# A change to a kernel

A Trainium2 kernel in Tile for eight cores. Each change is traced through the code before it is run; then its result is given, and at the end why.

## The inputs

From the reference program:

~~~python
kernel_name = 'mk_audio_tower_d1_tok_audfeat2048_r4_898000'
~~~

The reference program's inputs, by name, type and shape, before any split over the cores:

~~~text
x: bfloat16 [64, 750, 1]
L0_tok_W: bfloat16 [512, 128]
L0_tok_b: bfloat16 [512]
L0_attn_Wq: bfloat16 [512, 2048]
L0_attn_bq: bfloat16 [2048]
L0_attn_Wk: bfloat16 [512, 2048]
L0_attn_bk: bfloat16 [2048]
L0_attn_Wv: bfloat16 [512, 2048]
L0_attn_bv: bfloat16 [2048]
L0_attn_Wo: bfloat16 [2048, 512]
L0_attn_bo: bfloat16 [512]
L0_ffn_gate_w: bfloat16 [2816, 512]
L0_ffn_down_w: bfloat16 [512, 1408]
L0_ffn_gate_norm_w: bfloat16 [512]
L0_ffn_down_norm_w: bfloat16 [1408]
~~~

## The kernel

This version passes the check below.

~~~python
import concourse.bass as bass
from concourse import mybir
from concourse.libnrt import CoreAddress
from concourse.replica_groups import get_dma_mask_from_physical, logical_to_physical_core_id
BF = mybir.dt.bfloat16
F16 = mybir.dt.float16
F32 = mybir.dt.float32
ALU = mybir.AluOpType
ACT = mybir.ActivationFunctionType
AX = mybir.AxisListType
AXES = ("core_a", "core_b", "hbm")
NB = 8
T = 10
D = 512
H = 16
INTER = 1408
GC = 352
DC = 64
NEG = -1.0e30
SCALE = 1.0 / (128.0 ** 0.5)
M16 = 1536.0
M32 = 12582912.0
EPS = 1e-5
def input_shard_spec():
    return {
        "x": (AXES, None, None),
        "L0_attn_Wq": (None, AXES),
        "L0_attn_Wk": (None, AXES),
        "L0_attn_Wv": (None, AXES),
        "L0_attn_bv": (AXES,),
        "L0_attn_Wo": (AXES, None),
        "L0_ffn_gate_w": (AXES, None),
        "L0_ffn_down_w": (AXES, None),
    }
def kernel(tc, ins, outs):
    nc = tc.nc
    ET = mybir.EngineType
    with (
        tc.sbuf_pool(name="sb", bufs=1) as sb,
        tc.psum_pool(name="pf", bufs=1) as pf,
        tc.psum_pool(name="ps", bufs=4) as ps,
        tc.manual_schedule(engines={ET.PE, ET.Activation, ET.DVE, ET.Pool, ET.SP}),
    ):
        body(tc, nc, ins, outs, sb, pf, ps)
def body(tc, nc, ins, outs, sb, pf, ps):
    vec, act, pe, pool = nc.vector, nc.scalar, nc.tensor, nc.gpsimd
    out = outs[0].rearrange("b t d -> (b t) d")
    def bank(shape, dt=F32):
        return ps.tile(shape, dt, name="bank", tag="bank")
    def tile(shape, dt, name):
        return sb.tile(shape, dt, name=name)
    def row(name):
        return ins[name].rearrange("(o n) -> o n", o=1)
    def mm(o, lhsT, rhs, start, stop=True):
        pe.matmul(o, lhsT, rhs, start=start, stop=stop, skip_group_check=True)
    x8 = tile([NB, 750], BF, "x8")
    W = tile([128, 4, 128], BF, "W")
    bcol = tile([128, 4], BF, "bcol")
    bb = tile([2, 512], BF, "bb")
    wq = tile([128, 4, 256], BF, "wq")
    wk = tile([128, 4, 256], BF, "wk")
    gw = tile([128, 3, 512], BF, "gw")
    dwa = tile([64, 4, 256], BF, "dwa")
    dwb = tile([64, 4, 96], BF, "dwb")
    wv = tile([128, 4, 256], BF, "wv")
    wo = tile([128, 2, 512], BF, "wo")
    cbq = tile([128, 8, 256], BF, "cbq")
    cbk = tile([128, 8, 256], BF, "cbk")
    cv4 = tile([128, 2, 4], BF, "cv4")
    nc.vector.memset(cv4[:], 0.0)
    g1 = tile([96, 512], BF, "g1")
    g2a = tile([4, 256], BF, "g2a")
    g2m = tile([1, 4, 96], BF, "g2m")
    ld = nc.sync.dma_start
    act.dma_start(out=wq[:], in_=ins["L0_attn_Wq"].rearrange("(c d) n -> d c n", d=128))
    ld(out=W[:], in_=ins["L0_tok_W"].rearrange("(c d) p -> d c p", d=128))
    act.dma_start(out=bb[0:1, :], in_=row("L0_tok_b"))
    ld(out=x8[:], in_=ins["x"].rearrange("b s o -> b (s o)"))
    ld(out=bcol[:], in_=ins["L0_tok_b"].rearrange("(c d) -> d c", d=128))
    ld(out=gw[:, 0:2, :], in_=ins["L0_ffn_gate_w"][0:256, :].rearrange("(c d) n -> d c n", c=2))
    ld(out=gw[0:96, 2, :], in_=ins["L0_ffn_gate_w"][256:352, :])
    for t, n in ((wk, "L0_attn_Wk"), (wv, "L0_attn_Wv")):
        for c in range(2):
            sel = slice(2 * c, 2 * c + 2)
            ld(out=t[:, sel, :], in_=ins[n].rearrange("(c d) n -> d c n", c=4)[:, sel, :])
    ld(out=cv4[:].rearrange("p h j -> p (h j)")[:, 1:8:6], in_=ins["L0_attn_bv"].rearrange("(h d) -> d h", d=128))
    ld(out=bb[1:2, :], in_=row("L0_attn_bo"))
    act.preload_act_table(ACT.Exp)
    fillsrc = tile([128, 512], BF, "fillsrc")
    vec.memset(fillsrc[:], 0.0)
    mean_w = tile([128, 128], BF, "mean_w")
    vec.memset(mean_w[:], 1.0 / 512.0)
    ones = tile([2, 128], BF, "ones")
    vec.memset(ones[:], 1.0)
    ones32 = tile([128, 128], F32, "ones32")
    vec.memset(ones32[:], 1.0)
    wsum = tile([128, 4], F32, "wsum")
    vec.memset(wsum[:], 0.0)
    PT96 = tile([128, 3, 32], BF, "PT96")
    vec.memset(PT96[:], 0.0)
    PT80 = tile([128, 96], BF, "PT80")
    vec.memset(PT80[:], 0.0)
    st2 = tile([96, 2], F32, "st2")
    vec.memset(st2[:], 1.0)
    m16 = tile([128, 1], F32, "m16")
    vec.memset(m16[:], M16)
    nm16 = tile([128, 1], F32, "nm16")
    vec.memset(nm16[:], -M16)
    UT = [tile([128, 4, 96], BF, "UT%d" % i) for i in range(4)]
    for u in UT:
        vec.memset(u[:, :, 90:96], 0.0)
    wT = tile([32, 96], BF, "wT")
    vec.memset(wT[:, 90:96], 0.0)
    R2 = tile([128, 90], BF, "R2")
    st2b = tile([96, 4, 32], BF, "st2b")
    vec.memset(st2b[:], 0.0)
    irep = tile([96, 32], F32, "irep")
    Pblk = tile([96, 3, 128], BF, "Pblk")
    vec.memset(Pblk[:], 0.0)
    onesb = tile([128, 1], BF, "onesb")
    vec.memset(onesb[:], 1.0)
    ident = tile([128, 128], BF, "ident")
    pool.memset(ident[:], 1.0)
    pool.affine_select(out=ident[:], in_=ident[:], pattern=[[-1, 128]], compare_op=ALU.is_equal,
                       fill=0.0, base=0, channel_multiplier=1)
    dTp = pf.tile([128, 11, DC], BF, name="dTp")
    LB = [pf.tile([128, 512], F32, name="LB%d" % i) for i in range(2)]
    L = [b[0:96, 0:256].rearrange("p (h t) -> p h t", h=8) for b in LB]
    h2f = pf.tile([128, 512], F32, name="h2")
    h2 = h2f[0:96, :]
    H = [h2f[0:96, 0:256], LB[0][0:96, 256:512]]
    def warm(b, n):
        for _ in range(n):
            mm(b[0:96, 0:256], mean_w[:, 0:96], fillsrc[:, 0:256], True)
    Mq = tile([128, 256], BF, "Mq")
    Mk = tile([128, 256], BF, "Mk")
    cqrow = tile([128, 256], BF, "cqrow")
    ckrow = tile([128, 256], BF, "ckrow")
    Mqall = tile([128, 8, 256], BF, "Mqall")
    Mkall = tile([128, 8, 256], BF, "Mkall")
    wsgall = tile([128, 8, 3], F32, "wsgall")
    wsdall = tile([128, 8, 1], F32, "wsdall")
    Mvo = [tile([128, 512], BF, "Mvo%d" % i) for i in range(2)]
    Mvoall = [tile([128, 8, n], BF, "Mvoall%d" % i) for i, n in enumerate((512, 256, 256))]
    E4 = tile([4, 512], BF, "E4")
    Eall = tile([32, 512], BF, "Eall")
    gT = [tile([128, 4, n], BF, "gT%d" % i) for i, n in enumerate((256, 96))]
    gall = [tile([128, 8, 4, 256], BF, "gall0"), tile([128, 4, 8, 96], BF, "gall1")]
    dT = tile([128, 11, DC], BF, "dT")
    dall = tile([128, 8, 11, DC], BF, "dall")
    finall = [tile([80, 8, n], BF, "finall%d" % i) for i, n in enumerate((256, 256))]
    shared = [Mqall[:], Mkall[:], cbq[0:97:32], cbk[0:97:32], wsgall[:], wsdall[:], Mvoall[0][:], Mvoall[1][:], Mvoall[2][:], Eall[:],
              gall[0][:], gall[1][:], dall[:], finall[0][:], finall[1][:]]
    with tc.collective(replica_groups=[list(range(8))], shared_outs=shared, sems=len(shared)) as cc:
        used = []
        def gather(dst, src, pat="R p f -> S p R f"):
            i = len(used)
            used.append(i)
            inc = cc.remote_dma_broadcast_einops(dst, src, remote_sem=cc.sems[i], repeat=pat)
            return lambda: cc.wait_inc(cc.sems[i], inc, acquire=[dst])
        ld(out=cbq[1:98:32], in_=ins["L0_attn_bq"].rearrange("(o r n) -> o r n", o=1, r=8).to_broadcast([4, 8, 256]))
        ld(out=cbk[1:98:32], in_=ins["L0_attn_bk"].rearrange("(o r n) -> o r n", o=1, r=8).to_broadcast([4, 8, 256]))
        phalf = tile([128, 1], F32, "phalf")
        pool.memset(phalf[:], 0.5)
        mhalf = tile([128, 1], F32, "mhalf")
        pool.memset(mhalf[:], -0.5)
        mone = tile([128, 1], F32, "mone")
        pool.memset(mone[:], -1.0)
        w32 = tile([96, 8, 2, 2], BF, "w32")
        pool.memset(w32[:], 1.0)
        ident16 = tile([128, 128], F16, "ident16")
        pool.tensor_copy(ident16[:], ident[:])
        identf = tile([96, 96], F32, "identf")
        pool.tensor_copy(identf[:], ident[0:96, 0:96])
        repl = tile([32, 3, 32], BF, "repl")
        pool.tensor_copy(repl[:], ident[0:32, 0:32].unsqueeze(1).to_broadcast([32, 3, 32]))
        mask0 = tile([32, 32], BF, "mask0")
        pool.memset(mask0[:], NEG)
        for k in range(T):
            pool.affine_select(out=mask0[:], in_=mask0[:], pattern=[[-1, 32]], compare_op=ALU.not_equal,
                               fill=0.0, base=-3 * k, channel_multiplier=1)
        maskh = tile([32, 8, 32], BF, "maskh")
        pool.tensor_copy(maskh[:], mask0[:].unsqueeze(1).to_broadcast([32, 8, 32]))
        warm(h2, 8)
        mps = bank([128, 128])
        for c in range(4):
            mm(mps[:], mean_w[:], W[:, c, :], c == 0, c == 3)
        Wc = tile([128, 4, 129], BF, "Wc")
        for c in range(2):
            sel = slice(2 * c, 2 * c + 2)
            vec.tensor_tensor(out=Wc[:, sel, 0:128], in0=W[:, sel, :], in1=mps[:].unsqueeze(1).to_broadcast([128, 2, 128]),
                              op=ALU.subtract)
        wtp = bank([128, 4, 128], BF)
        for c in range(4):
            pe.transpose(wtp[:, c, :], W[:, c, :], ident[:])
        WT = tile([128, 512], BF, "WT")
        act.copy(WT[:], wtp[:].rearrange("p c d -> p (c d)"))
        xt = bank([128, T, NB], BF)
        for n in range(T):
            pe.transpose(xt[:, n, :], x8[:, 64 * n:64 * n + 128], ident[0:NB, 0:NB])
        vec.tensor_copy(PT96[:, 0:2, 0:30].rearrange("p g (n b) -> p g n b", b=3),
                        xt[:, :, 0:6].rearrange("p n (g b) -> p g n b", g=2))
        vec.tensor_copy(PT96[:, 2, 0:30].rearrange("p (n b) -> p n b", b=3)[:, :, 0:2], xt[:, :, 6:8])
        act.copy(PT80[:, 0:80].rearrange("p (b n) -> p n b", b=NB), xt[:])
        mq = bank([128, 256])
        for c in range(4):
            mm(mq[:], Wc[:, c, 0:128], wq[:, c, :], c == 0, c == 3)
        mpb = LB[1][:, 0:1]
        for c in range(4):
            mm(mpb, mean_w[:], bcol[:, c:c + 1], c == 0, c == 3)
        act.copy(Mq[:], mq[:])
        wait_Mq = gather(Mqall[:], Mq[:])
        mm(h2, PT96[:].rearrange("p g t -> p (g t)"), WT[:], True, False)
        mm(h2, ones[0:1, 0:96], bb[0:1, :], False)
        def w_abs(r):
            vec.tensor_reduce(out=wsum[:, r:r + 1], in_=gw[:, r, :], axis=AX.X, op=ALU.add, apply_absolute_value=True)
        w_abs(0)
        vec.tensor_tensor(out=Wc[:, :, 128], in0=bcol[:], in1=mpb.to_broadcast([128, 4]), op=ALU.subtract)
        st = tile([96, 6], F32, "st")
        vec.bn_stats(out=st[:], in_=h2)
        mv1 = tile([96, 2], F32, "mv1")
        vec.bn_aggr(out=mv1[:], in_=st[:])
        vec.tensor_scalar(out=mv1[:, 1:2], in0=mv1[:, 1:2], scalar1=EPS, scalar2=None, op0=ALU.add)
        rstd = st2[:, 0:1]
        mk = bank([128, 256])
        for c in range(4):
            mm(mk[:], Wc[:, c, 0:128], wk[:, c, :], c == 0, c == 3)
        act.copy(Mk[:], mk[:])
        wait_Mk = gather(Mkall[:], Mk[:])
        pool.tensor_tensor(out=st2[:, 0:1], in0=mv1[:, 1:2], in1=mhalf[0:96, :], op=ALU.pow)
        w_abs(1)
        cqp = bank([128, 256])
        for c in range(4):
            mm(cqp[:], Wc[:, c, 128:129].to_broadcast([128, 128]), wq[:, c, :], c == 0)
        act.copy(cqrow[:], cqp[:])
        wait_cq = gather(cbq[0:97:32], cqrow[0:97:32])
        mvT = tile([128, 2, 128], BF, "mvT")
        def mv_mm(h):
            mv = bank([128, 129])
            for c in range(4):
                mm(mv[:], wv[:, c, 128 * h:128 * h + 128], Wc[:, c, :], c == 0, c == 3)
            act.copy(mvT[:, h, :], mv[:, 0:128])
            act.copy(cv4[:, h, 2 * h:2 * h + 1], mv[:, 128:129])
        mv_mm(0)
        mv_mm(1)
        ptok = bank([96, 128], BF)
        pe.transpose(ptok[:], PT96[:].rearrange("p g t -> p (g t)"), ident[:])
        ckp = bank([128, 256])
        for c in range(4):
            mm(ckp[:], Wc[:, c, 128:129].to_broadcast([128, 128]), wk[:, c, :], c == 0)
        act.copy(ckrow[:], ckp[:])
        Pn = tile([96, 128], BF, "Pn")
        vec.tensor_scalar(out=Pn[:], in0=ptok[:], scalar1=rstd, scalar2=None, op0=ALU.mult)
        pool.tensor_copy(wo[0:96, 0, 0:1], Pn[:, 0:1])
        for h in range(2):
            ld(out=wo[:, h, :], in_=ins["L0_attn_Wo"][128 * h:128 * h + 128, :])
        wait_ck = gather(cbk[0:97:32], ckrow[0:97:32])
        gabs = tile([96, 512], BF, "gabs")
        act.activation(out=gabs[:], in_=gw[0:96, 2, :], func=ACT.Abs, accum_out=wsum[0:96, 2:3])
        wait_wsg = gather(wsgall[:], wsum[:, 0:3])
        pool.memset(dwa[:, 0, 0:1], 0.0)
        pool.memset(dwb[:, 0, 0:1], 0.0)
        dwd = ins["L0_ffn_down_w"].rearrange("p (r n) -> p r n", r=4)
        ld(out=dwa[:], in_=dwd[:, :, 0:256])
        ld(out=dwb[:], in_=dwd[:, :, 256:352])
        ld(out=g1[:], in_=row("L0_ffn_gate_norm_w").to_broadcast([96, 512]))
        g2d = ins["L0_ffn_down_norm_w"].rearrange("(r n) -> r n", r=4)
        ld(out=g2a[:], in_=g2d[:, 0:256])
        ld(out=g2m[:], in_=g2d[:, 256:352].unsqueeze(0))
        bones = tile([96, 3, 32], BF, "bones")
        pool.memset(bones[:], 1.0)
        pool.affine_select(out=bones[:], in_=bones[:], pattern=[[-32, 3], [0, 32]], compare_op=ALU.is_ge,
                           fill=0.0, base=0, channel_multiplier=1)
        pool.affine_select(out=bones[:], in_=bones[:], pattern=[[32, 3], [0, 32]], compare_op=ALU.is_ge,
                           fill=0.0, base=31, channel_multiplier=-1)
        pool.memset(finall[0][:, 1:8, :], 0.0)
        vec.tensor_copy(st2b[:, :, 0:2], st2[:].unsqueeze(1).to_broadcast([96, 4, 2]))
        pnp = bank([128, 96], BF)
        pe.transpose(pnp[:], Pn[:], ident[0:96, 0:96])
        PnT = tile([128, 90], BF, "PnT")
        vec.tensor_copy(PnT[:].rearrange("p (g t) -> p g t", g=3), pnp[:].rearrange("p (g t) -> p g t", g=3)[:, :, 0:30])
        r2p = bank([128, 96], BF)
        pe.transpose(r2p[:], st2b[:].rearrange("p q j -> p (q j)"), ident[0:96, 0:96])
        vec.tensor_copy(R2[:].rearrange("p (g t) -> p g t", g=3), r2p[:].rearrange("p (g t) -> p g t", g=3)[:, :, 0:30])
        vec.tensor_reduce(out=irep[:], in_=ident[0:96, 0:96].rearrange("p (g j) -> p j g", g=3), axis=AX.X, op=ALU.add)
        dg = tile([96, 32], BF, "dg")
        vec.tensor_scalar(out=dg[:], in0=irep[:], scalar1=rstd, scalar2=None, op0=ALU.mult)
        for g in range(3):
            vec.tensor_copy(Pblk[32 * g:32 * g + 32, g, :], Pn[32 * g:32 * g + 32, :])
        def mean_abs(wait, allt, n, name, P, sp):
            wait()
            k = allt.shape[1] * allt.shape[2]
            sp = sp[:, 0:k]
            pe.matmul(sp, ones32[:, 0:P], allt[:].rearrange("p r j -> p (r j)"), start=True, stop=True, skip_group_check=True)
            junk = tile([P, k], F32, name + "j")
            m = tile([P, 1], F32, name + "m")
            act.activation(out=junk[:], in_=sp, func=ACT.Identity, scale=1.0 / n, accum_out=m[:])
            inv = tile([P, 1], F32, name + "i")
            pool.tensor_scalar(out=m[:], in0=m[:], scalar1=EPS, scalar2=None, op0=ALU.max)
            pool.tensor_tensor(out=inv[:], in0=m[:], in1=mone[0:P, :], op=ALU.pow)
            return m, inv
        warm(LB[0], 2)
        wait_Mq()
        Q = tile([128, 3, 160, 3], BF, "Q")
        K = tile([128, 2, 8, 90], BF, "K")
        Qv = Q[:].rearrange("p g (n k) b -> p k (g n) b", k=16)
        qb = [bank([128, 4, 90]) for _ in range(4)]
        for blk in range(16):
            mm(qb[blk // 4][:, blk % 4, :], Mqall[:, blk // 2, 128 * (blk % 2):128 * (blk % 2) + 128], PnT[:], blk % 4 == 0, False)
        wait_cq()
        for k in range(4):
            for b4 in range(4):
                r, o = 2 * b4 + k // 2, 128 * (k % 2)
                mm(qb[b4][:, k, :], cbq[32 * b4:32 * b4 + 2, r, o:o + 128], R2[32 * b4:32 * b4 + 2, :], False)
        for b4 in range(4):
            src = qb[b4][:].rearrange("p k (m b) -> p k m b", b=3)
            (vec.tensor_copy, act.copy)[b4 % 2](Qv[:, 4 * b4:4 * b4 + 4], src)
        wait_Mk()
        kb = [b[:, 0:360].rearrange("p (k n) -> p k n", k=4) for b in (LB[0], LB[1], h2f)] + [bank([128, 4, 90])]
        for b4 in range(4):
            for k in range(4):
                mm(kb[b4][:, k, :], Mkall[:, 4 * (b4 % 2) + k, 128 * (b4 // 2):128 * (b4 // 2) + 128], PnT[:], k == 0, False)
        wait_ck()
        for k in range(4):
            for b4 in range(4):
                mm(kb[b4][:, k, :], cbk[32 * b4:32 * b4 + 2, 4 * (b4 % 2) + k, 128 * (b4 // 2):128 * (b4 // 2) + 128],
                   R2[32 * b4:32 * b4 + 2, :], False)
        def k_ev(b4, e):
            e(K[:, b4 // 2, 4 * (b4 % 2):4 * (b4 % 2) + 4, :], kb[b4][:])
        k_ev(0, vec.tensor_copy)
        k_ev(1, act.copy)
        wait_Mvo, mvb = [], []
        def mvo(h):
            b = bank([128, 512])
            mm(b[:], mvT[:, h, :], wo[:, h, :], True)
            mvb.append(b)
        def mvo_ev(h):
            act.copy(Mvo[h][:], mvb[h][:])
        def mvo_ag(k):
            src = Mvo[0][:] if k == 0 else Mvo[1][:, 256 * (k - 1):256 * k]
            wait_Mvo.append(gather(Mvoall[k][:], src))
        mvo(0)
        mvo_ev(0)
        mvo_ag(0)
        k_ev(2, vec.tensor_copy)
        k_ev(3, act.copy)
        wmg, wig = mean_abs(wait_wsg, wsgall, 2.0 * INTER * D, "g", 128, bank([128, 512]))
        gq = tile([128, 3, 512], F16, "gq")
        def blk(a, b, k):
            if k < 8:
                return a[:, k % 4, 128 * (k // 4):128 * (k // 4) + 128]
            return b.rearrange("p r n -> p (r n)")[:, 128 * (k - 8):128 * (k - 8) + 128]
        for i in range(2):
            if i:
                for kc in range(11):
                    pe.transpose(dTp[:, kc, :], blk(dwa[:], dwb[:], kc), ident[0:64, 0:64])
            mm(L[i], repl[:].rearrange("p g j -> p (g j)"), maskh[:], True, False)
            for r in range(8):
                h = 2 * r + i
                for g in range(3):
                    mm(L[i][32 * g:32 * g + 30, r, 0:30], Q[:, g, h * T:h * T + T, :].rearrange("p t b -> p (t b)"),
                       K[:, i, r, 30 * g:30 * g + 30], False)
        mx = tile([96, 2, 8], F32, "mx")
        Ds = [tile([96, 4, 32], F32, "Ds%d" % i) for i in range(4)]
        Ex = [tile([96, 4, 32], BF, "Ex%d" % i) for i in range(4)]
        sm = tile([96, 2, 8], F32, "sm")
        A = [tile([96, 4, 32], BF, "A%d" % i) for i in range(4)]
        AT = [tile([96, 4, 32], BF, "AT%d" % i) for i in range(4)]
        wtmp = tile([96, 2, 8, 32], F32, "wtmp")
        wred = tile([96, 2, 8], F32, "wred")
        rbc = tile([96, 32], BF, "rbc")
        ub = [None] * 4
        wait_g = [None, None]
        vt, ac = vec.tensor_copy, act.copy
        def sl(ch):
            return ch // 2, slice(4 * (ch % 2), 4 * (ch % 2) + 4)
        def s_exp(ch):
            i, s = sl(ch)
            vec.tensor_reduce(out=mx[:, i, s], in_=L[i][:, s, :], axis=AX.X, op=ALU.max)
            vec.tensor_tensor(out=Ds[ch][:], in0=L[i][:, s, :], in1=mx[:, i, s].unsqueeze(2).to_broadcast([96, 4, 32]), op=ALU.subtract)
            act.activation(out=Ex[ch][:], in_=Ds[ch][:], func=ACT.Exp, scale=SCALE)
        def s_norm(ch):
            i, s = sl(ch)
            vec.tensor_reduce(out=sm[:, i, s], in_=Ex[ch][:], axis=AX.X, op=ALU.add)
            vec.reciprocal(out=sm[:, i, s], in_=sm[:, i, s])
            (pool if ch < 3 else vec).tensor_tensor(out=A[ch][:], in0=Ex[ch][:], op=ALU.mult,
                                                    in1=sm[:, i, s].unsqueeze(2).to_broadcast([96, 4, 32]))
        def s_t(ch):
            vec.transpose(out=AT[ch][:].rearrange("p h t -> p (h t)"), in_=A[ch][:].rearrange("p h t -> p (h t)"))
        def s_w(ch):
            i, s = sl(ch)
            pool.tensor_tensor(out=wtmp[:, i, s], in0=A[ch][:], in1=rbc[:].unsqueeze(1).to_broadcast([96, 4, 32]), op=ALU.mult)
        def u_mm(ch):
            ub[ch] = bank([128, 3, 4, 30])
            for g in range(3):
                mm(ub[ch][:, g], Pblk[:, g, :], AT[ch][:, :, 0:30].rearrange("p h (n b) -> p h b n", b=3), g == 0)
        def u_ev(ch, parts):
            lo = 0
            for e, n in parts:
                e(UT[ch][:, lo:lo + n, 0:90].rearrange("p h (g j) -> p h g j", g=3),
                  ub[ch][:, :, lo:lo + n, :].rearrange("p g h j -> p h g j"))
                lo += n
        def o_mm(ch, ks=range(4), half=None):
            i, s = sl(ch)
            for k in ks:
                if half is None:
                    for j in range(2):
                        mm(H[j], UT[ch][:, k, :], Mvoall[0][:, s.start + k, 256 * j:256 * j + 256], False, False)
                else:
                    mm(H[half], UT[ch][:, k, :], Mvoall[1 + half][:, s.start + k, :], False, False)
        def w_red(i):
            vec.tensor_reduce(out=wred[:, i], in_=wtmp[:, i], axis=AX.X, op=ALU.add)
            vec.tensor_copy(w32[:, :, i, 0], wred[:, i, :])
        gtp = [None, None]
        def gate_t(j):
            gtp[j] = bank([128, 4, (256, 96)[j]], F16)
            for kc in range(4):
                for b in range(2):
                    if j == 0:
                        pe.transpose(gtp[0][:, kc, 128 * b:128 * b + 128], gq[:, b, kc * 128:kc * 128 + 128], ident16[:])
                    elif b == 0:
                        pe.transpose(gtp[1][:, kc, :], gq[0:96, 2, kc * 128:kc * 128 + 128], ident16[0:96, 0:96])
        def gate_ev(j):
            act.activation(out=gT[j][:], in_=gtp[j][:], func=ACT.Sign, bias=nm16[:])
        def gate_ag(j):
            wait_g[j] = gather(gall[j][:], gT[j][:], ("R p c f -> S p R c f", "R p c f -> S p c R f")[j])
        def gate_q(lo, n, P=128):
            pool.tensor_scalar(out=gq[0:P, lo:lo + n, :], in0=gw[0:P, lo:lo + n, :], scalar1=wig[0:P, :], scalar2=M16,
                               op0=ALU.mult, op1=ALU.add)
        gate_q(0, 1)
        s_exp(0)
        mvo(1)
        e4 = bank([4, 512])
        for h in range(2):
            mm(e4[:], cv4[:, h, :], wo[:, h, :], h == 0, h == 1)
        fb = bank([128, 512])
        rbp = fb[0:96, 0:32]
        mm(rbp, bones[:].rearrange("p g j -> p (g j)"), dg[:], True)
        s_exp(1)
        mvo_ev(1)
        for j in range(2):
            js = slice(256 * j, 256 * j + 256)
            mm(H[j], PT80[:], WT[:, js], True, False)
            mm(H[j], ones[:, 0:96], bb[:, js], False, False)
        s_norm(0)
        gate_q(1, 1)
        mvo_ag(1)
        mvo_ag(2)
        s_exp(2)
        act.copy(rbc[:], rbp)
        act.copy(E4[:], e4[:])
        s_t(0)
        s_norm(1)
        wait_E = gather(Eall[:], E4[:], "R p f -> S (R p) f")
        gate_q(2, 1, 96)
        u_mm(0)
        u_ev(0, [(ac, 4)])
        gate_t(0)
        s_exp(3)
        s_t(1)
        s_norm(2)
        s_w(0)
        u_mm(1)
        u_ev(1, [(ac, 4)])
        gate_ev(0)
        wait_Mvo[0]()
        o_mm(0)
        dabs = tile([128, 11, DC], BF, "dabs")
        act.activation(out=dabs[:], in_=dTp[:], func=ACT.Abs, accum_out=wsum[:, 3:4])
        s_norm(3)
        s_t(2)
        s_t(3)
        s_w(1)
        s_w(2)
        w_red(0)
        o_mm(1, range(2))
        u_mm(2)
        u_ev(2, [(vt, 4)])
        u_mm(3)
        u_ev(3, [(ac, 4)])
        o_mm(1, range(2, 4))
        s_w(3)
        wait_wsd = gather(wsdall[:], wsum[:, 3:4])
        gate_ag(0)
        w_red(1)
        wait_Mvo[1]()
        o_mm(2, half=0)
        wmd, wid = mean_abs(wait_wsd, wsdall, 1.0 * INTER * D, "d", 128, bank([128, 512]))
        o_mm(3, half=0)
        wtp2 = bank([32, 96], BF)
        pe.transpose(wtp2[:], w32[:].rearrange("p r i j -> p (r i j)"), ident[0:96, 0:96])
        vec.tensor_copy(wT[:, 0:90].rearrange("p (g b n) -> p g b n", g=3, b=3),
                        wtp2[:].rearrange("p (g t) -> p g t", g=3)[:, :, 0:30].rearrange("p g (n b) -> p g b n", b=3))
        wait_E()
        mm(H[0], wT[:], Eall[:, 0:256], False)
        st3 = tile([96, 2, 6], F32, "st3")
        vec.bn_stats(out=st3[:, 0], in_=H[0])
        wait_Mvo[2]()
        o_mm(2, half=1)
        mm(H[1], wT[:], Eall[:, 256:512], False)
        o_mm(3, half=1)
        vec.bn_stats(out=st3[:, 1], in_=H[1])
        dz = tile([128, 11, DC], F16, "dz")
        act.activation(out=dz[:], in_=dTp[:], func=ACT.Identity, scale=wid[:], bias=m16[:])
        gate_t(1)
        gate_ev(1)
        act.activation(out=dT[:], in_=dz[:], func=ACT.Sign, bias=nm16[:])
        act.preload_act_table(ACT.Silu)
        pool.memset(finall[1][:, 1:8, :], 0.0)
        wmgc = tile([96, 1], F32, "wmgc")
        pool.tensor_scalar(out=wmgc[:], in0=wmg[0:96, :], scalar1=EPS / 127.0, scalar2=None, op0=ALU.mult)
        m2 = tile([96, 2], F32, "m2")
        vec.bn_aggr(out=m2[:], in_=st3[:])
        y1 = tile([96, 512], F32, "y1")
        for j in range(2):
            js = slice(256 * j, 256 * j + 256)
            vec.scalar_tensor_tensor(out=y1[:, js], in0=H[j], scalar=m2[:, 0:1], in1=g1[:, js], op0=ALU.subtract, op1=ALU.mult)
        K1 = (EPS / 127.0) ** 2
        q1c = tile([96, 1], F32, "q1c")
        pool.tensor_scalar(out=q1c[:], in0=m2[:, 1:2], scalar1=(1.0 + EPS) * K1, scalar2=EPS * EPS * K1, op0=ALU.mult, op1=ALU.add)
        pool.tensor_tensor(out=q1c[:], in0=q1c[:], in1=mhalf[0:96, :], op=ALU.pow)
        wq1 = tile([96, 1], F32, "wq1")
        pool.tensor_scalar(out=wq1[:], in0=q1c[:], scalar1=wmgc[:], scalar2=1.0 / 127.0, op0=ALU.mult, op1=ALU.mult)
        gate_ag(1)
        wait_d = gather(dall[:], dT[:], "R p c f -> S p R c f")
        a1 = tile([96, 1], F32, "a1")
        vec.tensor_reduce(out=a1[:], in_=y1[:], axis=AX.X, op=ALU.max, apply_absolute_value=True)
        ag = tile([96, 1], F32, "ag")
        f1 = tile([96, 1], F32, "f1")
        ra1 = tile([96, 1], F32, "ra1")
        vec.reciprocal(out=ra1[:], in_=a1[:])
        vec.scalar_tensor_tensor(out=ag[:], in0=a1[:], scalar=wq1[:], in1=wmgc[:], op0=ALU.mult, op1=ALU.max)
        vec.scalar_tensor_tensor(out=f1[:], in0=ra1[:], scalar=127.0, in1=q1c[:], op0=ALU.mult, op1=ALU.min)
        xq = tile([96, 512], F16, "xq")
        xT = tile([128, 4, 96], BF, "xT")
        gcp = bank([128, 11])
        for b in range(2):
            mm(gcp[:, 4 * b:4 * b + 4], g2a[:, 128 * b:128 * b + 128], ident[0:4, 0:4], b == 0)
        for m in range(3):
            mm(gcp[:, 8 + m:9 + m], g2m[:].rearrange("o r q -> o (r q)")[:, 128 * m:128 * m + 128], ones[0:1, 0:1], False)
        warm(LB[1], 17)
        agp = bank([128, 96])
        pe.matmul(agp[:], ag[:].to_broadcast([96, 128]), identf[:], start=True, stop=True, skip_group_check=True)
        agb = tile([128, 96], F32, "agb")
        act.copy(agb[:], agp[:])
        g2c = tile([128, 11], F32, "g2c")
        act.copy(g2c[:], gcp[:])
        g2f = tile([128, 11, 80], BF, "g2f")
        act.copy(g2f[:], gcp[:].unsqueeze(2).to_broadcast([128, 11, 80]))
        warm(LB[1], 1)
        xp = []
        for j in range(2):
            js = slice(256 * j, 256 * j + 256)
            vec.tensor_scalar(out=xq[:, js], in0=y1[:, js], scalar1=f1[:], scalar2=M16, op0=ALU.mult, op1=ALU.add)
            xp.append(bank([128, 2, 96], F16))
            for c in range(2):
                pe.transpose(xp[j][:, c, :], xq[:, 256 * j + 128 * c:256 * j + 128 * c + 128], ident16[0:96, 0:96])
        for j in range(2):
            vec.scalar_tensor_tensor(out=xT[:, 2 * j:2 * j + 2, :], in0=xp[j][:], scalar=-M16,
                                     in1=agb[:].unsqueeze(1).to_broadcast([128, 2, 96]), op0=ALU.add, op1=ALU.mult)
        hh = tile([128, 11, 80], BF, "hh")
        y2 = tile([128, 11, 80], BF, "y2")
        sq = tile([128, 11, 80], BF, "sq")
        mxv = tile([128, 3, 80], BF, "mxv")
        h2s = tile([96, 512], F32, "h2s")
        for j in range(2):
            act.copy(h2s[:, 256 * j:256 * j + 256], H[j])
        stages = ((0, 2), (2, 3), (5, 3), (8, 2), (10, 1))
        sgs, yps = [None] * 5, [None] * 5
        ssq = h2f[0:80, 0:1]
        def g_mm(st_):
            k0, n = stages[st_]
            if k0 in (0, 8):
                wait_g[k0 // 8]()
            pp = []
            for u in range(2):
                p = bank([128, n, 80])
                for c in range(4):
                    for i in range(n):
                        k = k0 + i
                        mm(p[:, i, :], blk(gall[0][:, 4 * u:4 * u + 4, c, :], gall[1][:, c, 4 * u:4 * u + 4, :], k), xT[:, c, 0:80], c == 0 and i == 0, c == 3)
                if u == 0:
                    sgs[st_] = tile([128, n, 80], F32, "sg%d" % st_)
                    act.activation(out=sgs[st_][:], in_=p[:], func=ACT.Silu)
                yps[st_] = p
        def g_sel(st_):
            return slice(stages[st_][0], stages[st_][0] + stages[st_][1])
        def g_hh(st_):
            vec.tensor_tensor(out=hh[:, g_sel(st_), :], in0=sgs[st_][:], in1=yps[st_][:], op=ALU.mult)
        def g_sq(st_):
            act.activation(out=sq[:, g_sel(st_), :], in_=hh[:, g_sel(st_), :], func=ACT.Square)
        def g_y(st_, e=vec):
            sel = (slice(None), g_sel(st_), slice(None))
            e.tensor_tensor(out=y2[sel], in0=hh[sel], in1=g2f[sel], op=ALU.mult)
        def g_ss(st_):
            for i in range(stages[st_][1]):
                k = stages[st_][0] + i
                mm(ssq, sq[:, k, :], onesb[:], k == 0, k == 10)
        def g_mx(i, lo, hi):
            vec.tensor_reduce(out=mxv[:, i, :], in_=y2[:, lo:hi, :].rearrange("p k t -> p t k"), axis=AX.X, op=ALU.max,
                              apply_absolute_value=True)
        g_mm(0)
        g_mm(1)
        g_hh(0)
        g_sq(0)
        g_y(0)
        g_mx(0, 0, 2)
        g_mm(2)
        g_hh(1)
        g_sq(1)
        g_y(1, pool)
        g_ss(0)
        g_mm(3)
        g_hh(2)
        g_mx(1, 2, 5)
        g_ss(1)
        g_y(2, pool)
        g_mm(4)
        g_sq(2)
        g_hh(3)
        g_sq(3)
        vec.tensor_tensor(out=mxv[:, 0, :], in0=mxv[:, 0, :], in1=mxv[:, 1, :], op=ALU.max)
        g_hh(4)
        g_sq(4)
        g_ss(2)
        g_mx(2, 5, 8)
        vec.tensor_tensor(out=y2[:, 8:11, :], in0=hh[:, 8:11, :], in1=g2f[:, 8:11, :], op=ALU.mult)
        vec.tensor_tensor(out=mxv[:, 0, :], in0=mxv[:, 0, :], in1=mxv[:, 2, :], op=ALU.max)
        g_ss(3)
        g_ss(4)
        mt = bank([80, 4, 128], BF)
        for i, v in enumerate((y2[:, 8, :], y2[:, 9, :], y2[:, 10, :], mxv[:, 0, :])):
            pe.transpose(mt[:, i, :], v, ident[:])
        warm(LB[1], 8)
        vpre = tile([80, 1], F32, "vpre")
        K2 = (EPS / 127.0) ** 2
        vec.tensor_scalar(out=vpre[:], in0=ssq, scalar1=K2 / INTER, scalar2=EPS * K2, op0=ALU.mult, op1=ALU.add)
        pwi = tile([80, 1], F32, "pwi")
        pool.tensor_tensor(out=pwi[:], in0=vpre[:], in1=mhalf[0:80, :], op=ALU.pow)
        a2 = tile([80, 1], F32, "a2")
        vec.tensor_reduce(out=a2[:], in_=mt[:], axis=AX.XY, op=ALU.max, apply_absolute_value=True)
        f2 = tile([80, 1], F32, "f2")
        vec.reciprocal(out=a2[:], in_=a2[:])
        vec.scalar_tensor_tensor(out=f2[:], in0=a2[:], scalar=127.0, in1=pwi[:], op0=ALU.mult, op1=ALU.min)
        fbc = bank([128, 80])
        pe.matmul(fbc[:], f2[:].to_broadcast([80, 128]), identf[0:80, 0:80], start=True, stop=True, skip_group_check=True)
        warm(LB[1], 5)
        hT = tile([128, 11, 80], BF, "hT")
        hs = tile([128, 11, 80], F32, "hs")
        ops = [bank([80, 256]), bank([80, 256])]
        fbs = tile([128, 80], F32, "fbs")
        def q_s(lo, hi, e=vec, fb=fbc):
            e.tensor_tensor(out=hs[:, lo:hi, :], in0=y2[:, lo:hi, :], in1=fb[:].unsqueeze(1).to_broadcast([128, hi - lo, 80]),
                              op=ALU.mult)
        def q_r(lo, hi):
            vec.tensor_scalar(out=hT[:, lo:hi, :], in0=hs[:, lo:hi, :], scalar1=M32, scalar2=-M32, op0=ALU.add, op1=ALU.add)
        def d_mm(j, lo, hi):
            for c in range(lo, hi):
                mm(ops[j][:], hT[:, c, :], dall[:, 4 * j:4 * j + 4, c, :], c == 0, c == 10)
        q_s(0, 1)
        q_s(1, 3)
        q_r(0, 1)
        q_r(1, 3)
        q_s(3, 5)
        q_s(5, 7)
        act.copy(fbs[:], fbc[:])
        q_s(9, 11, pool, fbs)
        q_r(3, 5)
        q_r(5, 7)
        q_s(7, 9)
        q_r(7, 9)
        q_r(9, 11)
        wait_d()
        ad = tile([80, 1], F32, "ad")
        rf2 = tile([80, 1], F32, "rf2")
        wmdc = tile([80, 1], F32, "wmdc")
        vec.tensor_scalar(out=wmdc[:], in0=wmd[0:80, :], scalar1=EPS / 127.0, scalar2=None, op0=ALU.mult)
        vec.reciprocal(out=rf2[:], in_=f2[:])
        vec.tensor_scalar(out=ad[:], in0=rf2[:], scalar1=pwi[:], scalar2=wmdc[:], op0=ALU.mult, op1=ALU.mult)
        d_mm(0, 0, 3)
        d_mm(1, 0, 3)
        d_mm(0, 3, 11)
        ov = out.rearrange("(r i) d -> i r d", r=8)
        for j in range(2):
            if j:
                d_mm(1, 3, 11)
            vec.scalar_tensor_tensor(out=finall[j][:, 0, :], in0=ops[j][:], scalar=ad[:],
                                     in1=h2s[0:80, 256 * j:256 * j + 256], op0=ALU.mult, op1=ALU.add)
        base = len(used)
        for arm in tc.SwitchCoreId([mybir.EngineType.Pool]):
            rank = arm.logical % 8
            def phys(r):
                return logical_to_physical_core_id(arm.logical - rank + r, arm.node_id_4)
            if rank == 0:
                inc = sum(get_dma_mask_from_physical(phys(r), phys(0)).bit_count() for r in range(1, 8))
                for j in range(2):
                    cc.wait_inc(cc.sems[base + j], inc, acquire=[finall[j][:, 1:8, :]])
            else:
                to = CoreAddress.from_physical(phys(0))
                mask = get_dma_mask_from_physical(phys(rank), phys(0))
                for j in range(2):
                    cc.remote_dma(finall[j][:, rank, :], finall[j][:, 0, :], remote_sem=cc.sems[base + j],
                                  pid=to.pnc, routing_id=to.rid, dma_engine_mask=mask)
        for j in range(2):
            (nc.sync, nc.scalar)[j].dma_start(out=ov[:, :, 256 * j:256 * j + 256], in_=finall[j][:])
~~~

## The check

Each version is built for the chip and then run in the instruction-level simulator with its race detector on. The run must end, and the outputs must be finite and agree with the reference within bounds. A version can fail by a data race, a semaphore race, a deadlock, NaN or inf, wrong values, a read of memory that it has not written, or a refusal by the build. The simulator fills memory that was never written with NaN and refuses most reads of bytes that still belong to an earlier tile. Tile gives a tile its slot at its first write; tiles of one tag take their slots in the order in which the code first writes them, while other ready work may be reordered; a deadlock over slots is found when the kernel is built.

## Change 1, to the kernel above

~~~diff
--- before.py
+++ after.py
@@ -56,7 +56,9 @@
     x8 = tile([NB, 750], BF, "x8")
     W = tile([128, 4, 128], BF, "W")
     bcol = tile([128, 4], BF, "bcol")
-    bb = tile([2, 512], BF, "bb")
+    bb = tile([1, 512], BF, "bb")
+    Eb = tile([34, 512], BF, "Eb")
+    Eall = Eb[0:32, :]
     wq = tile([128, 4, 256], BF, "wq")
     wk = tile([128, 4, 256], BF, "wk")
     gw = tile([128, 3, 512], BF, "gw")
@@ -84,7 +86,7 @@
             sel = slice(2 * c, 2 * c + 2)
             ld(out=t[:, sel, :], in_=ins[n].rearrange("(c d) n -> d c n", c=4)[:, sel, :])
     ld(out=cv4[:].rearrange("p h j -> p (h j)")[:, 1:8:6], in_=ins["L0_attn_bv"].rearrange("(h d) -> d h", d=128))
-    ld(out=bb[1:2, :], in_=row("L0_attn_bo"))
+    ld(out=Eb[33:34, :], in_=row("L0_attn_bo"))
     act.preload_act_table(ACT.Exp)
     fillsrc = tile([128, 512], BF, "fillsrc")
     vec.memset(fillsrc[:], 0.0)
@@ -109,8 +111,8 @@
     UT = [tile([128, 4, 96], BF, "UT%d" % i) for i in range(4)]
     for u in UT:
         vec.memset(u[:, :, 90:96], 0.0)
-    wT = tile([32, 96], BF, "wT")
-    vec.memset(wT[:, 90:96], 0.0)
+    wT = tile([34, 96], BF, "wT")
+    vec.memset(wT[:], 1.0)
     R2 = tile([128, 90], BF, "R2")
     st2b = tile([96, 4, 32], BF, "st2b")
     vec.memset(st2b[:], 0.0)
@@ -143,7 +145,6 @@
     Mvo = [tile([128, 512], BF, "Mvo%d" % i) for i in range(2)]
     Mvoall = [tile([128, 8, n], BF, "Mvoall%d" % i) for i, n in enumerate((512, 256, 256))]
     E4 = tile([4, 512], BF, "E4")
-    Eall = tile([32, 512], BF, "Eall")
     gT = [tile([128, 4, n], BF, "gT%d" % i) for i, n in enumerate((256, 96))]
     gall = [tile([128, 8, 4, 256], BF, "gall0"), tile([128, 4, 8, 96], BF, "gall1")]
     dT = tile([128, 11, DC], BF, "dT")
@@ -267,6 +268,7 @@
         g2d = ins["L0_ffn_down_norm_w"].rearrange("(r n) -> r n", r=4)
         ld(out=g2a[:], in_=g2d[:, 0:256])
         ld(out=g2m[:], in_=g2d[:, 256:352].unsqueeze(0))
+        pool.tensor_copy(Eb[32:33, :], bb[0:1, :])
         bones = tile([96, 3, 32], BF, "bones")
         pool.memset(bones[:], 1.0)
         pool.affine_select(out=bones[:], in_=bones[:], pattern=[[-32, 3], [0, 32]], compare_op=ALU.is_ge,
@@ -434,6 +436,7 @@
         for h in range(2):
             mm(e4[:], cv4[:, h, :], wo[:, h, :], h == 0, h == 1)
         fb = bank([128, 512])
+        warm(fb, 2)
         rbp = fb[0:96, 0:32]
         mm(rbp, bones[:].rearrange("p g j -> p (g j)"), dg[:], True)
         s_exp(1)
@@ -441,7 +444,6 @@
         for j in range(2):
             js = slice(256 * j, 256 * j + 256)
             mm(H[j], PT80[:], WT[:, js], True, False)
-            mm(H[j], ones[:, 0:96], bb[:, js], False, False)
         s_norm(0)
         gate_q(1, 1)
         mvo_ag(1)
@@ -451,7 +453,7 @@
         act.copy(E4[:], e4[:])
         s_t(0)
         s_norm(1)
-        wait_E = gather(Eall[:], E4[:], "R p f -> S (R p) f")
+        wait_E = gather(Eall, E4[:], "R p f -> S (R p) f")
         gate_q(2, 1, 96)
         u_mm(0)
         u_ev(0, [(ac, 4)])
@@ -485,19 +487,19 @@
         w_red(1)
         wait_Mvo[1]()
         o_mm(2, half=0)
-        wmd, wid = mean_abs(wait_wsd, wsdall, 1.0 * INTER * D, "d", 128, bank([128, 512]))
-        o_mm(3, half=0)
         wtp2 = bank([32, 96], BF)
         pe.transpose(wtp2[:], w32[:].rearrange("p r i j -> p (r i j)"), ident[0:96, 0:96])
-        vec.tensor_copy(wT[:, 0:90].rearrange("p (g b n) -> p g b n", g=3, b=3),
+        vec.tensor_copy(wT[0:32, 0:90].rearrange("p (g b n) -> p g b n", g=3, b=3),
                         wtp2[:].rearrange("p (g t) -> p g t", g=3)[:, :, 0:30].rearrange("p g (n b) -> p g b n", b=3))
+        o_mm(3, half=0)
         wait_E()
-        mm(H[0], wT[:], Eall[:, 0:256], False)
+        mm(H[0], wT[:], Eb[:, 0:256], False)
         st3 = tile([96, 2, 6], F32, "st3")
         vec.bn_stats(out=st3[:, 0], in_=H[0])
+        wmd, wid = mean_abs(wait_wsd, wsdall, 1.0 * INTER * D, "d", 128, bank([128, 512]))
         wait_Mvo[2]()
         o_mm(2, half=1)
-        mm(H[1], wT[:], Eall[:, 256:512], False)
+        mm(H[1], wT[:], Eb[:, 256:512], False)
         o_mm(3, half=1)
         vec.bn_stats(out=st3[:, 1], in_=H[1])
         dz = tile([128, 11, DC], F16, "dz")
@@ -506,7 +508,6 @@
         gate_ev(1)
         act.activation(out=dT[:], in_=dz[:], func=ACT.Sign, bias=nm16[:])
         act.preload_act_table(ACT.Silu)
-        pool.memset(finall[1][:, 1:8, :], 0.0)
         wmgc = tile([96, 1], F32, "wmgc")
         pool.tensor_scalar(out=wmgc[:], in0=wmg[0:96, :], scalar1=EPS / 127.0, scalar2=None, op0=ALU.mult)
         m2 = tile([96, 2], F32, "m2")
@@ -523,6 +524,7 @@
         pool.tensor_scalar(out=wq1[:], in0=q1c[:], scalar1=wmgc[:], scalar2=1.0 / 127.0, op0=ALU.mult, op1=ALU.mult)
         gate_ag(1)
         wait_d = gather(dall[:], dT[:], "R p c f -> S p R c f")
+        pool.memset(finall[1][:, 1:8, :], 0.0)
         a1 = tile([96, 1], F32, "a1")
         vec.tensor_reduce(out=a1[:], in_=y1[:], axis=AX.X, op=ALU.max, apply_absolute_value=True)
         ag = tile([96, 1], F32, "ag")
~~~

### Trace

1. The hunks in order.
   - `bb` shrinks to one row. `Eb` [34, 512] appears, and `Eall` becomes the view `Eb[0:32, :]`.
   - The `L0_attn_bo` load goes to `Eb[33:34, :]`.
   - `wT` grows to 34 rows and is filled with 1.0.
   - The separate `Eall` tile is dropped.
   - Pool copies `bb[0:1, :]` to `Eb[32:33, :]`.
   - `warm(fb, 2)` is put before `rbp`.
   - The bias matmul into `H[j]` is removed.
   - The gather takes `Eall` directly.
   - `wtp2` moves ahead of `o_mm(3, half=0)`, and `mean_abs` "d" moves behind the first `bn_stats`. This touches tag `bank`.
   - The two `wT` matmuls contract 34 rows.
   - The memset of `finall[1][:, 1:8, :]` moves from before `wmgc` to after `gate_ag(1)` and the gather of `dT`.

2. Does anything still use row 1 of `bb`? The remaining reads are `mm(h2, ones[0:1, 0:96], bb[0:1, :], False)` and the new Pool copy, both of row 0, which `act.dma_start(out=bb[0:1, :], ...)` fills. The `bb[:, js]` read is gone. Closed.

3. Who writes the 34 rows of `Eb`? Rows 0 to 31 come from eight `E4` blocks of four rows: rank 0 gives 0..3, rank 3 gives 12..15, rank 7 gives 28..31. Row 32 is the Pool copy and row 33 is the sync load. The local writes and the remote rows do not overlap. `wait_E()` acquires rows 0:32, while Tile's own dependencies cover the other two for PE. The Pool copy stays in SBUF with starts 0 and 32 and one row; one dtype serves both sides. Every byte is written before the matmul.

4. Is the bias sum preserved? Formerly `ones[:, 0:96]` times the two rows of `bb` added tok_b + bo. Now rows 32 and 33 of `wT` are 1.0 and meet tok_b and bo. The copy writes only `wT[0:32, 0:90]`, so the ones survive. Each `H[j]` gets exactly one `wT` matmul, with columns 0:256 and 256:512, so the bias enters once. Values agree.

5. Columns 90:96 of `wT` are now 1 in rows 0:32 instead of 0. Does this reach the output? `H` rows 90..95 receive a sum of all `Eall` rows, which is finite. Later work reads `xT[:, c, 0:80]` and `h2s[0:80]`. `agp` multiplies by `identf`, so finite pad rows contribute zero elsewhere. The pads cannot alter tokens 0..79.

6. Accumulation flags: `mm(H[j], PT80[:], WT[:, js], True, False)` still opens each group, and everything after it has start False. The removed matmul was in the middle. The Trainium skill's PSUM page says a start clears bits over the whole bank, and no other start enters the h2 or LB[0] bank between there and `bn_stats`; `warm(fb, 2)` goes to a `bank` tile. In `fb` the two warm writes and `rbp` are all PE writes in program order, and `rbp` starts again with True over 32 columns, so the warm values in those columns are overwritten. Closed.

7. Can the bank reorder deadlock? The order of first writes is ub0, gtp0, ub1, ub2, ub3, wtp2, the "d" bank, gtp1. With four slots, wtp2, the "d" bank and gtp1 take slots as they come free: `u_ev(1)` releases ub1's, `gate_ev(0)` gtp0's and `u_ev(2)` ub2's. All of those releases are issued earlier and depend on nothing later. The `wsd`, `E` and `Mvo` sends also precede their waits on every core. `wid` is made before `dz` reads it, and `wmg` is untouched. No cycle.

8. The moved memset: which other writes touch `finall[1][:, 1:8, :]`? On every rank r from 1 to 7, `cc.remote_dma(finall[j][:, rank, :], finall[j][:, 0, :], ...)` writes slot r of core 0. On core 0 the memset must precede those arrivals, and its own `cc.wait_inc` comes only after them, so it orders just the later output read.

9. What can carry an order from core 0's memset to rank 3's remote write? Rank 3 sends after `finall[1][:, 0, :]`, after `d_mm(1, ...)`, after `wait_d()`, and after `wait_g[1]` in `g_mm(3)`. Those waits are met by core 0's broadcasts of `dT` and `gT[1]`. Formerly the memset stood before both broadcasts in code order, so a Pool-issued broadcast came behind it and its arrival could carry the order. Now the code is `gate_ag(1)`, `wait_d = gather(...)`, then `pool.memset(finall[1][:, 1:8, :], 0.0)`. The memset follows the last broadcast.

10. Does core 0 send anything after the memset? Following the rest of the code: `g_y`, `q_s` and `pwi` on Pool are local; the last branch has rank 0 only waiting. No semaphore increment leaves core 0 after the memset. So rank 3's write of slot 3 and core 0's zeroing of slot 3 have no chain between them, whichever engine issues the broadcasts. In time the memset probably comes many microseconds earlier, but nothing enforces it; a late Pool would wipe received results.

11. Does `finall[0]` share this? Its memset sits near `bones`, before several later broadcasts such as E, `gT` and `dT`, so its order still has carriers. Only half 1 has lost its carrier. Ready signals from collective entry cannot help, since the memset lies long after entry.

12. Weighing: the bias fold, the 34-row contraction, the bank order and the warm matmuls all hold. The one fault is the unordered pair on `finall[1][:, 1:8, :]` of core 0, present on every schedule as a missing order. Values would likely come out right, so the race detector is expected to report first; the remaining doubt is whether the collective's unprinted internals add an order.

Verdict before the run: it fails with a data race (chance of passing: 27 in 100).

### Result

The version failed with a data race.

~~~text
concourse.bass_interp.WorkerRaceCondition: Worker process crashed during simulation: 1 (exit code 1)
Worker 1 raised bass_rust.RaceCondition: Multi-core race on finall1_204: prior op issued by core 0, current op issued by core 2 (detected on core 0)
WRITE(finall1_204) without proper synchronization with prior op WRITE(finall1_204) which is core 0 Pool instruction #54, but this WRITE is only synchronized with core 0 Pool instructions through #52.
Prior Instruction I-718 :  PL Memset out=[dt.bfloat16@finall1_204_set+256:[[2048, 80], [1, 1792]]] mode=Const constant=0  update:S[Pool_88]++1 layer=timed_kernel
Current Instruction I-1010 :  PL RemoteDMAHostgenTriggerAnt wait:S[DVE_88]>=114 out=[dt.bfloat16@finall1_204_set+512:[[2048, 80], [1, 256]]] in=[dt.bfloat16@finall1_204_set:[[2048, 80], [1, 256]]] local_sem_update=SyncUpdate(sync_type='semaphore', id=131, ant_name='DMAHOSTGEN3_88', update_mode='sem-add-imm', update_value=16, update_reg=None) dma_engine_masks=[65535] alu_ops=[0] n_srcs=[1] n_dsts=[1] dst_core_ids=[4] dst_routing_ids=[0] dst_write_sems=[115] dst_write_sem_names=['collective_14_88'] src_core_ids=[256] src_read_sems=[256] src_read_sem_names=['']  layer=timed_kernel
Prior Instruction Traceback:
File "kernel.py", line 44, in kernel
body(tc, nc, ins, outs, sb, pf, ps)
File "kernel.py", line 527, in body
pool.memset(finall[1][:, 1:8, :], 0.0)
Current Instruction Traceback:
File "kernel.py", line 44, in kernel
body(tc, nc, ins, outs, sb, pf, ps)
File "kernel.py", line 704, in body
cc.remote_dma(finall[j][:, rank, :], finall[j][:, 0, :], remote_sem=cc.sems[base + j],
~~~

## Trying a fix

Steps 9 and 10 found it. Core 0's memset I-718 is Pool instruction #54; core 2's I-1010 into slot 2 is ordered only through #52. The memset must precede the last broadcast; placing it before gate_ag(1) keeps the change's earlier Pool arithmetic first.

~~~diff
--- before.py
+++ after.py
@@ -523,7 +523,7 @@
         wq1 = tile([96, 1], F32, "wq1")
         pool.tensor_scalar(out=wq1[:], in0=q1c[:], scalar1=wmgc[:], scalar2=1.0 / 127.0, op0=ALU.mult, op1=ALU.mult)
+        pool.memset(finall[1][:, 1:8, :], 0.0)
         gate_ag(1)
         wait_d = gather(dall[:], dT[:], "R p c f -> S p R c f")
-        pool.memset(finall[1][:, 1:8, :], 0.0)
         a1 = tile([96, 1], F32, "a1")
         vec.tensor_reduce(out=a1[:], in_=y1[:], axis=AX.X, op=ALU.max, apply_absolute_value=True)
~~~

The memset now stands before both late broadcasts. Every sender's finall[1] slot 0 depends on d_mm, which reads dall after wait_d(), so core 0's dT arrival carries the order again. The patch adds no instruction, bank or memory, and the memset waits for nothing new. The remaining risk is a value or end-of-run fault hidden behind the race; the bias fold traces clean, so it weighs little. Chance of passing: 94 in 100.

The patched version failed with a data race.

~~~text
concourse.bass_interp.WorkerRaceCondition: Worker process crashed during simulation: 1 (exit code 1)
Worker 1 raised bass_rust.RaceCondition: Multi-core race on finall1_204: prior op issued by core 0, current op issued by core 1 (detected on core 0)
WRITE(finall1_204) without proper synchronization with prior op WRITE(finall1_204) which is core 0 Pool instruction #54, but this WRITE is only synchronized with core 0 Pool instructions through #52.
Prior Instruction I-716 :  PL Memset out=[dt.bfloat16@finall1_204_set+256:[[2048, 80], [1, 1792]]] mode=Const constant=0  update:S[Pool_88]++1 layer=timed_kernel
[cut]
~~~

### A second try, on top of the first

The run shows that the first fault remains: its object was right, its patch fell short. Core 0's memset moved from I-718 to I-716, yet is still Pool #54, and order still ends at #52, so the two broadcasts took no Pool number. Counting back, wq1 is #53 and the pow into q1c #52. wq1 reads q1c and so waits for #52; likely that is the last Pool completion the queue awaits before the broadcasts. Standing ahead of a broadcast in code does not make it wait for the memset's completion. The memset has to precede a Pool instruction whose completion is awaited before them. Ahead of wmgc it becomes #50, with the q1c chain behind it; hence that moved line alone is undone. The message is cut after I-716.

~~~diff
--- before.py
+++ after.py
@@ -509,4 +509,5 @@
         act.activation(out=dT[:], in_=dz[:], func=ACT.Sign, bias=nm16[:])
         act.preload_act_table(ACT.Silu)
+        pool.memset(finall[1][:, 1:8, :], 0.0)
         wmgc = tile([96, 1], F32, "wmgc")
         pool.tensor_scalar(out=wmgc[:], in0=wmg[0:96, :], scalar1=EPS / 127.0, scalar2=None, op0=ALU.mult)
@@ -523,5 +524,4 @@
         wq1 = tile([96, 1], F32, "wq1")
         pool.tensor_scalar(out=wq1[:], in0=q1c[:], scalar1=wmgc[:], scalar2=1.0 / 127.0, op0=ALU.mult, op1=ALU.mult)
-        pool.memset(finall[1][:, 1:8, :], 0.0)
         gate_ag(1)
         wait_d = gather(dall[:], dT[:], "R p c f -> S p R c f")
~~~

With the memset at #50, the wait for the pow into q1c, now #53, covers it before both broadcasts leave, and their arrivals carry that order to every sender of finall[1]. This is the place it had in the passing kernel, and no later Pool arithmetic changes. The rest of the change stays. What remains is a fault hidden behind the race, such as wrong values from the bias fold, which traces clean. Chance of passing: 95 in 100.

The patched version passed the check.

The run confirms the order on `finall[1]` and shows no second fault; the patched version was not run on a chip. The patch cures the race, since the memset's completion is now awaited before the late broadcasts. It gives up one moved line: the clear stands again ahead of the `wmgc` and `q1c` arithmetic. Beside the memset of `finall[0]` is another place, not run. With the sends that this kernel has, the first try's "must precede the last broadcast" is necessary but does not suffice. The second try's "has to precede a Pool instruction" is stricter than the rule: a wait for the memset's own completion before a late broadcast would serve as well.

## Why change 1 failed

Core 2 can learn how far core 0's Pool has got only from what core 0 sends, and a send vouches for an earlier Pool write only when that write's completion was awaited before the send. Code order alone does not give this: with the memset between `wq1` and `gate_ag(1)`, the order reached no further than before. The message shows that the memset raises a Pool semaphore when it is done; that the wait of `wq1` for the pow is what carries the order is inferred from the two counts and the passing run. Before the change the memset stood ahead of that chain, so the wait covered it. Core 0's `cc.wait_inc` executes nothing by default; it holds its own later accesses of the acquired slots, not the memset before it.

On a chip only the checker objects, as far as the printed text shows: core 2 cannot push before its down-projection and `finall` work, which follow core 0's last send, while core 0's Pool reaches the memset directly after that send. That gap is not measured.

The trace in hindsight. Steps 8 to 10 found the pair of writes and rightly saw that no send of core 0 follows the memset. The first try showed that this is only half of the condition: step 9 lets a broadcast carry the order because it comes behind the memset in code, and the run asks for the memset's completion as well. Step 12's doubt, whether unprinted internals add an order, is settled: they add none that suffices. Step 7's list starts at ub0, after the banks of `mvo(1)`, `e4` and `fb`, and from there it is complete up to gtp1 and in code order. wtp2 is four after gtp0, the "d" bank four after ub1, gtp1 four after ub2, so with four slots the releases it names are enough. The patched version's pass bears out the bias fold and the bank order.

To carry over. When a local clear of a buffer that other cores push into is moved, check that this core still sends, after the clear, something each pusher waits for, directly or through another core, before its push, and that the clear's completion is awaited before that send; a place ahead of the send in the code is not enough, and the receiver's own `cc.wait_inc` gives no such order.
